# A change to a kernel

A Trainium2 kernel in raw Bass. Each change is traced through the code before it is run; then its result is given, and at the end why.

## The inputs

The reference program's inputs, by name, type and shape:

~~~text
L0_attn_x: float32 [4, 1024, 128]
L0_attn_log_A_diag: float32 [128, 16]
L0_attn_B_w: float32 [16, 128]
L0_attn_C_w: float32 [128, 16]
L0_attn_D_vec: float32 [128]
L0_ffn_ln1_w: float32 [128]
L0_ffn_ln1_b: float32 [128]
L0_ffn_ln2_w: float32 [128]
L0_ffn_ln2_b: float32 [128]
L0_ffn_conv_w: float32 [128, 1, 3]
L0_ffn_attn_w: float32 [128, 384]
L0_ffn_proj_w: float32 [128, 128]
L0_ffn_router_w: float32 [128, 4]
L0_ffn_expert_wv: float32 [4, 128, 1024]
L0_ffn_expert_proj: float32 [4, 512, 128]
~~~

## The kernel

This version passes the check below. Parts that the changes do not touch are left out, as marked.

~~~python
from contextlib import ExitStack
import numpy as np
import concourse.bass as bass
from concourse import mybir
F32 = mybir.dt.float32
BF16 = mybir.dt.bfloat16
U32 = mybir.dt.uint32
ALU = mybir.AluOpType
ACT = mybir.ActivationFunctionType
AX_X = mybir.AxisListType.X
P = 128
NB = 4
T = 1024
D = 128
S = 16
CH = 8
# ... lines 17 to 19 left out
HG = 4
KT = T // P
NE = 4
# ... lines 23 to 32 stand in the diff
HIGH = 0xFFFFF000
RATE_MAX = 1e4
SCALE = float(1.0 / np.sqrt(np.float32(HD)))
# ... lines 36 to 39 left out
C_SIN = C_COS + T
C_DS = C_SIN + T
# ... lines 42 to 45 left out
C_ONE = C_CM + CH
C_LOW = C_ONE + P
C_K = C_LOW + P
C_TI = C_K + NB * KT
C_ER = C_TI + TILES
C_P = C_ER + NE
C_ID = C_P + 1
C_IDZ = C_ID + NB * CH
C_ALL = C_IDZ + 2 * NE
def constants():
# ... lines 56 to 58 left out
    for a in range(2):
        row = 64 * a + n % 64
# ... lines 61 to 85 left out
class Chain:
    def __init__(self, eng, sem):
        self.eng, self.sem, self.base, self.n = eng, sem, 0, 0
    def done(self, ins):
        ins.then_inc(self.sem, 1)
        self.n += 1
    def sync(self):
        self.eng.wait_ge(self.sem, self.base + self.n)
    def link(self, ins):
        self.done(ins)
        self.sync()
# ... lines 97 to 106 left out
    for half in range(2):
# ... lines 108 to 114 left out
EXPU = exp_units()
def place(n, heads, h):
    return h % 2, (h - heads[0]) // 2 * n
def rows(h, k):
# ... lines 119 to 122 left out
def layer_kernel(nc, const, x, log_a, b_w, c_w, d_vec, ln1_w, ln1_b, ln2_w, ln2_b, conv_w,
                 attn_w, proj_w, router_w, expert_wv, expert_proj, out):
    ctx = ExitStack()
    with ctx:
        def sb(name, shape, dt=F32):
            return ctx.enter_context(nc.sbuf_tensor(name, shape, dt))
        def sem(name):
            return ctx.enter_context(nc.semaphore(name))
        cst = sb("cst", [P, C_COS])
        small = sb("small", [P, C_ALL - C_DS])
        def con(at, n):
            return small[:, at - C_DS:at - C_DS + n]
# ... lines 135 to 143 left out
        vecs = sb("vecs", [P, 8])
        x1 = sb("x1", [P, NB, CH, D])
        v_all = sb("v_all", [P, NB, KT, NH, VC])
        o_all = sb("o_all", [P, NB, KT, D])
        eps_t = sb("eps_t", [P, 1])
# ... lines 149 to 170 left out
        ra.at = max(ra.at, region + 8 * 4 * T * 2)
# ... lines 172 to 198 left out
        rb = Region()
        qs, ks = [], []
        for g in range(HG):
            qs.append(rb(f"qs{g}", [P, 2, T], F32R))
            ks.append(rb(f"ks{g}", [P, 2, T], F32R))
        vs = [rb(f"vs{g}", [P, KT, 4, VW]) for g in range(2)]
        pT = [rb(f"pT{n}", [P, T]) for n in range(4)]
        oT = [rb(f"oT{n}", [P, 512]) for n in range(2)]
        mx = [rb(f"mx{n}", [P, 2, 2, KT]) for n in range(2)]
        mxb = [rb(f"mxb{n}", [P, 2, 2, 4]) for n in range(2)]
# ... lines 209 to 220 stand in the diff
        scc = [rc(f"scc{u}", [P, 2, CH]) for u in range(2)]
        lmax = rc("lmax", [P, CH])
        pick = rc("pick", [P, CH, NE])
# ... lines 224 to 228 left out
        rank = rc("rank", [P, CH])
        count = rc("count", [P, NE])
        zero8 = rc("zero8", [P, CH])
# ... lines 232 to 238 stand in the diff
        jump_e = rc("jump_e", [P, NE])
        past = rc("past", [P, TILES, NE])
        past_j = rc("past_j", [P, TILES, NE])
# ... lines 242 to 265 stand in the diff
        s_set_act = sem("setup_act")
        s_set_dve = sem("setup_dve")
        s_set_pool = sem("setup_pool")
# ... lines 269 to 313 left out
        s_otr = sem("o_transposed")
        s_oca = sem("o_turned")
# ... lines 316 to 323 stand in the diff
        s_lg = sem("logits_ready")
# ... lines 325 to 361 stand in the diff
        MROW = 16 * 2
        HALF0 = sum(1 for e in EXPU if e[0] == 0)
# ... lines 364 to 379 left out
        PLACE = {p: i for i, p in enumerate(PLACES)}
# ... lines 381 to 384 left out
        AT_P = (2, 12, 23, 33)
        AT_Z = (7, 18, 29, 38)
        AT_L = (9, 20, 31, 39)
# ... lines 388 to 397 stand in the diff
            for r in range(2):
                for c in range(2):
# ... lines 400 to 405 left out
                if not first:
                    eng.dma_start(qs[g][64 * r + KR:64 * r + KM, :, :].bitcast(F32),
                                  zero2[:, :].unsqueeze(1).broadcast_to([2, 2, T])).then_inc(s_stage[g], 16)
        @block.sync
        def _(sp):
# ... lines 411 to 456 left out
            def load_experts(two):
                for e in two:
                    sp.dma_start(w_exp[:, e, 0:2 * DFF], expert_wv[e]).then_inc(s_experts, 16)
                    sp.dma_start(w_exp[:, e, 2 * DFF:WE].rearrange("p (f d) -> p f d", d=D),
# ... lines 461 to 479 left out
            sp.dma_start(h_sorted[NE * REGION:ROWS, :].rearrange("(e p) d -> p e d", p=P),
                         zrow[:, NE:2 * NE, :]).then_inc(s_zero, 16)
            sp.wait_ge(s_plan, 1)
# ... lines 483 to 519 stand in the diff
            def tp(out_, in_, k=P):
                return nc.tensor.transpose(out_, in_, ident[0:k, 0:k])
            pe.sem_inc(s_mr, MR_CREDIT)
            pe.sem_inc(s_ex, EX_CREDIT)
            for u in range(2):
                pe.sem_inc(s_vc[u], VC_CREDIT)
                pe.sem_inc(s_rope[u], ROPE_CREDIT)
            pe.sem_inc(s_oc, OC_CREDIT)
            pe.wait_ge(s_params, 16 * 8)
            tp(ps[:, 0, 0:S], bw_s[:, :], S).then_inc(s_set_pe, 1)
            pe.wait_ge(s_set_dve, 1)
            tp(ps[:, 1, 0:P], a_rep[:, :, :].rearrange("d j s -> d (j s)"))
            tp(ps[:, 1, P:2 * P], c_rep[:, :, :].rearrange("d j s -> d (j s)"))
            tp(ps[:, 2, 0:G], lg_g[:, :], G)
            tp(ps[:, 2, G:2 * G], cw_g[:, :], G).then_inc(s_set_pe, 1)
            pe.wait_ge(s_set_dve, 2)
            with pe.Fori(0, 2) as i:
                for u in range(2):
                    pe.wait_ge(s_x[u], 16 * i + 16)
                    pe.wait_ge(s_vc[u], i + VC_CREDIT)
                    for r in range(CH):
                        last = tp(ps[:, 4 * u + r // 4, (r % 4) * P:(r % 4 + 1) * P], xt[u][:, r, :])
# ... lines 542 to 645 left out
            def exp_unit(n, g, idx):
                half, j, q0, nq, heads = EXPU[idx]
# ... lines 648 to 665 left out
            def weigh(n, par, idx):
                half, j, q0, nq, heads = EXPU[idx]
# ... lines 668 to 672 left out
                if j == 0:
                    pe.wait_ge(s_oc, 2 * n + half + OC_CREDIT)
# ... lines 675 to 683 left out
            def turn_max(n, par, bank):
                pe.wait_ge(s_mg, n + 1)
                pe.sem_inc(s_mgr, 1)
                tp(ps[0:64, bank, 0:P], mxs[par][:, :, :, :, :].rearrange("p r j s t -> p (r j s t)")).then_inc(s_mt, 1)
            def turn_out(n, half, bank=5):
                pe.wait_ge(s_oc, 2 * n + half + 1 + OC_CREDIT)
# ... lines 690 to 704 left out
            def turn_o(b):
# ... lines 706 to 710 left out
                elif b < NB - 1:
                    pe.wait_ge(s_x2, b)
# ... lines 713 to 796 left out
            pe.wait_ge(s_experts, 16 * 2 * NE)
            pe.wait_ge(s_on, 2 * 4 * NB)
# ... lines 799 to 856 stand in the diff
            for u in range(2):
                act.sem_inc(s_stored[u], STORED_CREDIT)
            act.sem_inc(s_pv, PV_CREDIT)
            for g in range(HG):
                act.sem_inc(s_stage[g], STAGE_CREDIT)
            act.sem_inc(s_ot, OT_CREDIT)
            act.wait_ge(s_params, 16 * 8)
            A(lg_d[:, :], lg_d[:, :], ACT.Exp)
            A(lg_g[:, :], lg_g[:, :], ACT.Exp).then_inc(s_set_act, 1)
            act.wait_ge(s_set_dve, 2)
            A(pu[:, :], aT[:, :], ACT.Exp, scale=small[:, C_PU - C_DS:C_PU - C_DS + 1])
            for r in range(CH):
                at = C_PI - C_DS + r
                A(pi[:, r, :], aT[:, :], ACT.Exp, scale=small[:, at:at + 1])
                last = A(ph[:, r, :], aG[:, :], ACT.Exp, scale=-float(r + 1))
# ... lines 872 to 874 left out
            for i in range(2):
                for u in range(2):
                    act.wait_ge(s_xtr[u], i + 1)
                    A(xT[u][:, 0:4, :], ps[:, 4 * u, :].rearrange("p (r c) -> p r c", c=P),
                      ACT.Copy).then_inc(s_xTa[u], 1)
                for u in range(2):
                    for m in range(2):
                        act.wait_ge(s_var[u], 2 * i + m + 1)
                        src = mv[u][:, :, 1] if m == 0 else sc[u][:, 3, :]
                        A(sc[u][:, 4 * m, :], src, ACT.Sqrt, bias=eps_t[:, 0:1]).then_inc(s_sd[u], 1)
                    act.wait_ge(s_hzt[u], i + 1)
                    slots = hT[u][:, 2:T + 2].rearrange("c (p r) -> c r p", r=CH)
# ... lines 887 to 891 left out
                if i == 1:
                    for g in range(HG):
                        A(qs[g][:, :, :], cos[:, :].unsqueeze(1).broadcast_to([P, 2, T]), ACT.Identity, scale=0.0)
                        A(ks[g][:, :, :], cos[:, :].unsqueeze(1).broadcast_to([P, 2, T]), ACT.Identity, scale=0.0,
                          bias=con(C_ONE, 1)).then_inc(s_clear, 1)
                        if g == 0:
# ... lines 898 to 900 left out
                            stage(act, 0, 0, first=True)
                for u in range(2):
                    act.wait_ge(s_v[u], i + 1)
                    for h in range(2):
                        last = A(v_all[:, 2 * i + u, 4 * h:4 * h + 4, :, 0:HD],
                                 ps[:, 4 * u + h, :].rearrange("p (t h d) -> p t h d", t=4, d=HD), ACT.Copy)
                    last.then_inc(s_vc[u], 1)
            def negate_max(n, bank, first=False):
                act.wait_ge(s_mt, n + 1)
                if not first:
                    act.wait_ge(s_mrow, MROW * n)
                A(m_neg[:, :], ps[0:64, bank, 0:P], ACT.Copy, scale=-1.0).then_inc(s_mn, 1)
            def copy_out(n, half):
                units = HALF0 if half == 0 else NEU
                act.wait_ge(s_pv, NEU * n + units + PV_CREDIT)
                act.wait_ge(s_ot, 2 * n + half - 1 + OT_CREDIT)
                A(oT[half][:, :], ps[:, 4, :], ACT.Copy).then_inc(s_oc, 1)
            def beside(at):
                for b in range(NB):
                    if at == AT_O[b] + 1:
                        if b == 0:
                            act.wait_ge(s_es, NEU * (4 * NB - 2))
                        act.wait_ge(s_otr, b + 1)
# ... lines 924 to 932 stand in the diff
                          bias=vecs[:, 3:4]).then_inc(s_h2, 1)
            def exp_unit(n, k):
                half, j, q0, nq, heads = EXPU[k]
# ... lines 936 to 939 left out
                A(pT[k % 4][:, 0:w].rearrange("p (r q) -> p r q", r=2), ps[:, pair:pair + 2, 0:w // 2],
                  ACT.Exp, scale=SCALE).then_inc(s_ex, 1)
# ... lines 942 to 957 left out
            step(4 * NB, at=0)
            step(4 * NB + 1, head=False, at=NEU)
# ... lines 960 to 1010 stand in the diff
            chain = Chain(dve, s_dve)
            for u in range(2):
                dve.sem_inc(s_low[u], LOW_CREDIT)
            def merge_halves(to, stats, tmp):
                m0, m1, v0, v1 = (stats[:, :, c] for c in (1, 4, 2, 5))
                V.tensor_tensor(tmp[:, 0, :], m0, m1, ALU.add)
                V.tensor_tensor(tmp[:, 1, :], m0, m1, ALU.subtract)
                chain.link(V.tensor_tensor(tmp[:, 2, :], v0, v1, ALU.add))
                V.tensor_scalar(to[:, :, 0], tmp[:, 0, :], 0.5, None, ALU.mult)
                chain.link(V.scalar_tensor_tensor(out=tmp[:, 3, :], in0=tmp[:, 1, :], scalar=0.25,
                                                  in1=tmp[:, 1, :], op0=ALU.mult, op1=ALU.mult))
                return V.scalar_tensor_tensor(out=to[:, :, 1], in0=tmp[:, 2, :], scalar=1.0 / D,
                                              in1=tmp[:, 3, :], op0=ALU.mult, op1=ALU.add)
            V.memset(eps_t[:, :], EPS)
# ... lines 1025 to 1031 left out
            V.tensor_scalar(d_one[:, :], d_one[:, :], 1.0, None, ALU.add)
            V.tensor_copy(c_rep[:, :, :], cw_d[:, :].unsqueeze(1).broadcast_to([P, CH, S]))
# ... lines 1034 to 1062 left out
            base = chain.n
            with dve.Fori(0, 2) as i:
# ... lines 1065 to 1081 left out
                def first_moments(u):
# ... lines 1083 to 1086 left out
                    merge_halves(mv[u], st[u], hv[u]).then_inc(s_var[u], 1)
                def normalise_mixed(u):
# ... lines 1089 to 1099 left out
                    V.reciprocal(sc[u][:, 5, :], sc[u][:, 4, :]).then_inc(s_x1[u], 1)
                def convolve(u):
                    dve.wait_ge(s_hT[u], i + 1)
                    for k in range(3):
                        if k == 0:
                            ins = V.tensor_scalar(hc[u][:, :], hT[u][:, 0:T], vecs[:, 4:5], None, ALU.mult)
                        else:
                            ins = V.scalar_tensor_tensor(out=hc[u][:, :], in0=hT[u][:, k:T + k],
# ... lines 1108 to 1111 left out
                        else:
                            ins.then_inc(s_hc[u], 1)
                def turn(u, k):
# ... lines 1115 to 1120 left out
                    V.tensor_tensor(tq[k][:, :], tq[k][:, :], tr[k][:, :], ALU.add).then_inc(s_sum[k], 1)
# ... lines 1122 to 1144 left out
            def combine(n, par):
                dve.wait_ge(s_mr, NMU * (n + 1) + MR_CREDIT)
                chain.link(V.tensor_tensor(mx[par][:, :, :, 4:8], mx[par][:, :, :, 4:8], mxb[par][:, :, :, :], ALU.max))
                high, low = mxs[par][:, :, 0, :, :], mxs[par][:, :, 1, :, :]
                chain.link(V.tensor_scalar(high.bitcast(U32), mx[par][:, :, :, :].bitcast(U32), HIGH, None,
                                           ALU.bitwise_and))
                V.tensor_tensor(low, mx[par][:, :, :, :], high, ALU.subtract).then_inc(s_mg, 1)
            def normalise(n, b, eg, half, bank=5):
                dve.wait_ge(s_ot, 2 * n + half + 1 + OT_CREDIT)
                o = ps[:, bank, :].rearrange("p (t h d) -> p t h d", t=4, h=4)
                chain.link(V.reciprocal(rden[half][:, :, :], o[:, :, :, HD]))
                dst = o_all[:, b, 4 * half:4 * half + 4, 32 * eg:32 * eg + 32].rearrange(
                    "p t (h d) -> p t h d", d=HD)
                V.tensor_tensor(dst, o[:, :, :, 0:HD], rden[half][:, :, :].unsqueeze(3).broadcast_to([P, 4, 4, HD]),
                                ALU.mult).then_inc(s_on, 1)
            def step(n, g, b, tail=True):
# ... lines 1161 to 1165 left out
                        normalise(n - 2, b, (g + 2) % 4, 0, ring_bank(n, OUT_0))
                    if idx == AFTER_1 and tail:
                        normalise(n - 2, b, (g + 2) % 4, 1, ring_bank(n, OUT_1))
# ... lines 1169 to 1185 stand in the diff
            def add_and_normalise(b):
                u = b % 2
                dve.wait_ge(s_pj, b + 1)
                if b == 0:
                    V.memset(zero8[:, :], 0.0)
                    V.memset(count[:, :], 0.0)
                if b > 1:
                    dve.wait_ge(s_acc, b - 1)
# ... lines 1194 to 1206 stand in the diff
                lg = ps[:, BANK_L[b], 0:CH * NE].rearrange("p (r e) -> p r e", e=NE)
                chain.link(V.tensor_reduce(lmax[:, :], lg, AX_X, ALU.max))
                chain.link(V.tensor_tensor(pick[:, :, :], lg, lmax[:, :].unsqueeze(2).broadcast_to([P, CH, NE]),
                                           ALU.is_ge))
                chain.link(V.tensor_scalar(left[:, :], pick[:, :, 0], -1.0, 1.0, ALU.mult, ALU.add))
                for e in range(1, NE):
                    chain.link(V.tensor_tensor(pick[:, :, e], pick[:, :, e], left[:, :], ALU.mult))
                    if e < NE - 1:
                        chain.link(V.tensor_tensor(left[:, :], left[:, :], pick[:, :, e], ALU.subtract))
                V.tensor_reduce(rowc[:, :], pick[:, :, :].rearrange("p r e -> p e r"), AX_X, ALU.add
                                ).then_inc(s_rc, 1)
                for e in range(NE):
                    last = V.tensor_tensor_scan(incl[:, :, e], pick[:, :, e], zero8[:, :], 0.0, ALU.add, ALU.add)
                chain.link(last)
            def choose_rows(b):
                dve.wait_ge(s_rp, b + 1)
                chain.link(V.tensor_tensor(offs[:, :], ps[:, BANK_R[b], 0:NE], count[:, :], ALU.add))
                V.tensor_tensor(count[:, :], ps[:, BANK_R[b], NE:2 * NE], count[:, :], ALU.add)
                chain.link(V.tensor_tensor(offs[:, :], offs[:, :], con(C_ER, NE), ALU.add))
                chain.link(V.tensor_tensor(incl[:, :, :], incl[:, :, :],
                                           offs[:, :].unsqueeze(1).broadcast_to([P, CH, NE]), ALU.add))
                chain.link(V.tensor_tensor(incl[:, :, :], incl[:, :, :], pick[:, :, :], ALU.mult))
                chain.link(V.tensor_reduce(rank[:, :], incl[:, :, :], AX_X, ALU.add))
                V.tensor_copy(dest[:, b, :], rank[:, :]).then_inc(s_dest, 1)
            for at in range(AT_END):
# ... lines 1232 to 1234 left out
                for b in range(NB):
                    if at == AT_P[b]:
                        add_and_normalise(b)
                    if at == AT_L[b]:
                        pick_experts(b)
                    if at == AT_R[b]:
# ... lines 1241 to 1247 stand in the diff
            chain.link(V.tensor_scalar(offs[:, :], count[:, :], con(C_P, 1), None, ALU.add))
            V.tensor_reduce(tiles_e[:, :], above[:, :, :], AX_X, ALU.add)
            chain.link(V.tensor_tensor(last_row[:, :], offs[:, :], con(C_ER, NE), ALU.add))
            chain.link(V.tensor_scalar(tail[:, :], last_row[:, :], 1.0, None, ALU.add))
            chain.link(V.tensor_copy(cum_e[:, :], tiles_e[:, :]))
            for e in range(1, NE):
                chain.link(V.tensor_tensor(cum_e[:, e:e + 1], cum_e[:, e:e + 1], cum_e[:, e - 1:e], ALU.add))
            V.tensor_scalar(jump_e[:, :], tiles_e[:, :], -float(P), float(REGION), ALU.mult, ALU.add)
            chain.link(V.tensor_tensor(past[:, :, :], con(C_TI, TILES).unsqueeze(2).broadcast_to([P, TILES, NE]),
                                       cum_e[:, :].unsqueeze(1).broadcast_to([P, TILES, NE]), ALU.is_ge))
            chain.link(V.tensor_tensor(past_j[:, :, :], past[:, :, :],
                                       jump_e[:, :].unsqueeze(1).broadcast_to([P, TILES, NE]), ALU.mult))
            V.tensor_reduce(tile_f[:, 0, :], past[:, :, :], AX_X, ALU.add)
            chain.link(V.tensor_reduce(tile_f[:, 1, :], past_j[:, :, :], AX_X, ALU.add))
# ... lines 1262 to 1316 stand in the diff
                w = w_qkv[:, k * D:(k + 1) * D].rearrange("c (g s r a d) -> c g s r a d", s=2, r=2, a=2, d=HD // 2)
                f = w_qk[:, k * D:(k + 1) * D].rearrange("c (g r a d s) -> c g r a d s", s=2, r=2, a=2, d=HD // 2)
                o = w_rot[:, k * D:(k + 1) * D].rearrange("c (g r a d s) -> c g r a d s", s=2, r=2, a=2, d=HD // 2)
                for s in range(2):
                    for a in range(2):
                        G_.tensor_copy(f[:, :, :, a, :, s], w[:, :, s, :, a, :])
                        G_.tensor_copy(o[:, :, :, a, :, s], w[:, :, s, :, 1 - a, :])
            pool.wait_ge(s_set_act, 2)
            G_.tensor_copy(decay[:, :, :], ph[:, CH - 1, :].unsqueeze(2).broadcast_to([P, G, P])
                           ).then_inc(s_pool, 1)
            pool.wait_ge(s_pool, 2)
            G_.memset(decay[:, :, 0:1], 0.0).then_inc(s_set_pool, 1)
            with pool.Fori(0, 2) as i:
                for u in range(2):
                    pool.wait_ge(s_xtr[u], i + 1)
                    G_.tensor_tensor(xt[u][:, :, :], xt[u][:, :, :], d_one[:, :].unsqueeze(1).broadcast_to([P, CH, D]),
                                     ALU.mult).then_inc(s_xd[u], 1)
                for u in range(2):
                    pool.wait_ge(s_x1[u], i + 1)
                    G_.tensor_tensor(hz[u][:, :, :], x1[:, 2 * i + u, :, :],
                                     sc[u][:, 5, :].unsqueeze(2).broadcast_to([P, CH, D]), ALU.mult
                                     ).then_inc(s_hz[u], 1)
                for u in range(2):
                    m = 2 * i + u
                    for k in range(2):
                        pool.wait_ge(s_high[k], m + 1)
                        G_.tensor_tensor(part[k][1][:, :], tq[k][:, :], part[k][0][:, :], ALU.subtract
# ... lines 1344 to 1347 left out
            for n in range(2):
                G_.memset(vs[n][:, :, :, :].rearrange("p t h c -> p (t h c)"), 0.0).then_inc(s_vclear, 1)
            def values(n, b, g):
                pool.wait_ge(s_vclear, 2)
                G_.tensor_copy(vs[g % 2][:, :, :, 0:VC], v_all[:, b, :, 4 * g:4 * g + 4, :]
                               ).then_inc(s_vst, 1)
            for n in range(4 * NB):
                if n > 1:
# ... lines 1356 to 1391 stand in the diff
_OUTS = [((NB, T, D), "float32")]
def kernel(**inputs):
# ... lines 1394 to 1399 left out
    for name, a in [("constants", constants())] + [(n, inputs[n]) for n in _INS]:
        a = _np.ascontiguousarray(a)
        arrays[f"in_{name}_dram"] = a
        args.append(nc.dram_tensor(f"in_{name}_dram", a.shape, _mybir.dt.from_np(a.dtype), kind="ExternalInput").ap())
    for i, (shape, dtype) in enumerate(_OUTS):
        dt = _mybir.dt.from_np(_np.dtype(dtype))
        args.append(nc.dram_tensor(f"out_{i}_dram", shape, dt, kind="ExternalOutput").ap())
# ... lines 1407 to 1409 left out
~~~

## The check

Each version is built for the chip and then run in the instruction-level simulator with its race detector on. The run must end, and the outputs must be finite and agree with the reference within bounds. A version can fail by a data race, a semaphore race, a deadlock, NaN or inf, wrong values, a read of memory that it has not written, or a refusal by the build. The simulator fills memory that was never written with NaN and refuses most reads of bytes that still belong to an earlier tile.

## Change 1, to the kernel above

~~~diff
--- before.py
+++ after.py
@@ -23,10 +23,12 @@
 DFF = 512
 FT = DFF // P
 EPS = 1e-5
-TILES = NB * KT + NE
+TILES = NB * KT + NE - 1
+SLOTS = 16
 REGION = NB * T + P
 ROWS = NE * REGION + NE * P
-DI = D + 1
+DR = 2 * D + 1
+ROOT_START = float(0xDF3759DF)
 WE = 2 * DFF + FT * D
 MASKED = -1e30
 F32R = mybir.dt.float32r
@@ -209,12 +211,13 @@
         mxs = [rb(f"mxs{n}", [P, 2, 2, 2, KT]) for n in range(2)]
         m_neg = rb("m_neg", [64, P])
         rden = [rb(f"rden{n}", [P, 4, 4]) for n in range(2)]
+        w_exp_at = rb.at
         w_exp = rb("w_exp", [P, NE, WE])
+        zz = [rb(f"zz{u}", [P, CH, DR]) for u in range(2)]
         rc = Region()
         turned_c = [rc(f"turned_c{u}", [P, T]) for u in range(2)]
         x2 = [rc(f"x2{u}", [P, CH, D]) for u in range(2)]
         table_c = rc("table_c", [P, 2])
-        zz = [rc(f"zz{u}", [P, CH, DI]) for u in range(2)]
         stc = [rc(f"stc{u}", [P, CH, 6]) for u in range(2)]
         mvc = [rc(f"mvc{u}", [P, CH, 2]) for u in range(2)]
         hvc = [rc(f"hvc{u}", [P, 4, CH]) for u in range(2)]
@@ -232,7 +235,7 @@
         dest = rc("dest", [P, NB, CH], U32)
         assert rc.at <= region + 4 * 4 * T * 2
         tail = rc("tail", [P, NE], U32)
-        zrow = rc("zrow", [P, 2 * NE, DI])
+        zrow = rc("zrow", [P, 2 * NE, DR])
         above = rc("above", [P, NE, NB * KT])
         tiles_e = rc("tiles_e", [P, NE])
         cum_e = rc("cum_e", [P, NE])
@@ -242,24 +245,27 @@
         tile_f = rc("tile_f", [P, 2, TILES])
         tile_expert = rc("tile_expert", [P, TILES], U32)
         tile_row = rc("tile_row", [P, TILES], U32)
-        h_row = [rc(f"h_row{k}", [P, DI]) for k in range(4)]
+        h_row = [rc(f"h_row{k}", [P, DR]) for k in range(SLOTS)]
+        sum_row = rc("sum_row", [P, SLOTS, D])
+        st_row = rc("st_row", [P, SLOTS, 6])
+        mv_row = rc("mv_row", [P, SLOTS, 2])
+        root_row = rc("root_row", [P, SLOTS])
+        half_row = rc("half_row", [P, SLOTS])
+        try_row = rc("try_row", [P, SLOTS])
         hT_t = [rc(f"hT_t{k}", [P, P]) for k in range(2)]
         gate = [rc(f"gate{k}", [P, DFF]) for k in range(2)]
         act_v = [rc(f"act_v{k}", [P, DFF]) for k in range(2)]
         act_T = [rc(f"act_T{k}", [P, FT, P]) for k in range(2)]
         y_row = [rc(f"y_row{k}", [P, D]) for k in range(4)]
-        y_id = [rc(f"y_id{k}", [P, 1], U32) for k in range(4)]
-        yg = rc("yg", [P, NB, CH, D])
-        assert rc.at <= rb.at - 4 * NE * WE
+        assert rc.at <= w_exp_at
         ps = ctx.enter_context(nc.psum_tensor("ps", [P, 8, 512], F32))
         def banks(a, n):
             return ps[:, a:a + n, :].rearrange("p a c -> p (a c)")
         q_parts = nc.dram_tensor("q_parts", (NB, HG, 2, 2, HD, 2, T), F32, kind="Internal").ap()
         k_parts = nc.dram_tensor("k_parts", (NB, HG, 2, 2, HD, 2, T), F32, kind="Internal").ap()
-        h_sorted = nc.dram_tensor("h_sorted", (ROWS, DI), F32, kind="Internal").ap()
-        y_rows = nc.dram_tensor("y_rows", (NB * T + 2 * NE * P, D), F32, kind="Internal").ap()
+        h_sorted = nc.dram_tensor("h_sorted", (ROWS, DR), F32, kind="Internal").ap()
         x_v = x.rearrange("b (p r) d -> b p r d", r=CH)
-        out_v = out.rearrange("b (p r) d -> b p r d", r=CH)
+        out_rows = out.rearrange("b t d -> (b t) d")
         s_params = sem("params_loaded")
         s_weights = sem("weights_loaded")
         s_experts = sem("experts_loaded")
@@ -316,8 +322,6 @@
         s_pj = sem("projected")
         s_x2 = sem("x2_ready")
         s_acc = sem("x1_x2_summed")
-        s_varc = sem("variance2_ready")
-        s_sdc = sem("deviation2_ready")
         s_zz = sem("zz_ready")
         s_zt = sem("zz_transposed")
         s_h2 = sem("h2_turned")
@@ -325,37 +329,29 @@
         s_rc = sem("rows_counted")
         s_rp = sem("ranks_ready")
         s_dest = sem("rows_chosen")
-        s_varf = [sem(f"variance3_ready{u}") for u in range(2)]
-        s_sdf = [sem(f"deviation3_ready{u}") for u in range(2)]
         s_scat = [sem(f"tokens_scattered{u}") for u in range(2)]
         s_plan = sem("tiles_planned")
         s_tail = sem("tails_cleared")
         s_zrow = sem("zeros_ready")
-        s_ysc = sem("expert_out_released")
-        s_id = sem("token_numbers_kept")
         s_aT = sem("activations_transposed")
         s_aTc = sem("activations_turned")
         s_zero = sem("spare_rows_cleared")
-        s_hrow = [sem(f"tokens_loaded{k}") for k in range(4)]
+        s_hrow = [sem(f"tokens_loaded{k}") for k in range(SLOTS)]
         s_tT = sem("tokens_transposed")
         s_hTt = sem("tokens_turned")
+        s_mom = sem("row_moments_ready")
+        s_root = sem("row_roots_ready")
+        s_row = sem("rows_normalised")
         s_gv = sem("gate_value_ready")
         s_sg = sem("gate_silu_ready")
         s_av = sem("activations_ready")
         s_yy = sem("expert_out_ready")
         s_yr = sem("expert_out_copied")
-        s_yst = [sem(f"expert_out_stored{k}") for k in range(4)]
-        s_yg = [sem(f"expert_out_loaded{u}") for u in range(2)]
-        s_fin = [sem(f"sum_ready{u}") for u in range(2)]
-        s_res = [sem(f"result_ready{u}") for u in range(2)]
-        s_nb = [sem(f"shift_ready{u}") for u in range(2)]
-        s_resa = [sem(f"result_ready_act{u}") for u in range(2)]
-        s_out = [sem(f"result_stored{u}") for u in range(2)]
+        s_yst = [sem(f"expert_out_stored{k}") for k in range(SLOTS)]
         block = ctx.enter_context(nc.Block())
         VC_CREDIT = ROPE_CREDIT = LOW_CREDIT = 1
         STORED_CREDIT = 16
         MR_CREDIT, EX_CREDIT, PV_CREDIT, OC_CREDIT, OT_CREDIT = 2, 2, 4, 1, 2
-        OUT_CREDIT, RES_CREDIT = 16, 1
         NMU, NEU = len(MAXU), len(EXPU)
         STAGE = 16 * 14
         STAGE_CREDIT = 16 * 2
@@ -388,10 +384,12 @@
         AT_R = (11, 22, 34, 40)
         AT_END = 41
         BANK_O, BANK_P, BANK_L, BANK_R = (6, 6, 6, 0), (6, 6, 6, 2), (6, 6, 6, 4), (7, 7, 7, 5)
-        def tile_turn(k, slot):
-            if isinstance(k, int):
-                return 16 * (k // 4 + 1)
-            return 4 * (k - slot) + 16
+        GROUPS = [range(k, k + 4) for k in range(0, TILES - 3, 4)]
+        GROUPS = GROUPS + [range(GROUPS[-1].stop, TILES)]
+        ROOT_STEPS = 13
+        GROUP_OF = {k: i for i, t in enumerate(GROUPS) for k in t}
+        def loaded(k):
+            return 16 * (k // SLOTS + 1)
         def stage(eng, b, g, first=False):
             q_g = q_parts[b].rearrange("g r j d s t -> g r (j d) (s t)")
             k_g = k_parts[b].rearrange("g r j d s t -> g r j d (s t)")
@@ -483,37 +481,19 @@
             for e in range(NE):
                 row = sp.value_load(tail[0:1, e:e + 1], min_val=0, max_val=ROWS - P)
                 sp.dma_start(h_sorted[bass.ds(row, P), :], zrow[:, e, :]).then_inc(s_tail, 16)
-            rows = [sp.value_load(tile_row[0:1, k:k + 1], min_val=0, max_val=ROWS - P) for k in range(4)]
             sp.wait_ge(s_zero, 16)
             sp.wait_ge(s_tail, 16 * NE)
             for u in range(2):
                 sp.wait_ge(s_scat[u], 16 * 2 * CH)
-            for k in range(4):
-                sp.dma_start(h_row[k][:, :], h_sorted[bass.ds(rows[k], P), :]).then_inc(s_hrow[k], 16)
-            def load_tile(k, slot):
-                sp.wait_ge(s_tT, k - 3)
-                sp.wait_ge(s_id, k - 3)
-                row = sp.value_load(tile_row[0:1, bass.ds(k, 1)], min_val=0, max_val=ROWS - P)
-                sp.dma_start(h_row[slot][:, :], h_sorted[bass.ds(row, P), :]).then_inc(s_hrow[slot], 16)
-            with sp.Fori(1, TILES // 4) as m:
-                for j in range(4):
-                    load_tile(4 * m + j, j)
-            for k in range(4):
-                sp.wait_ge(s_yst[k], tile_turn(TILES - 4 + k, k))
-            for i in range(2):
-                for u in range(2):
-                    b = 2 * i + u
-                    if i > 0:
-                        sp.wait_ge(s_yg[u], 16 * i)
-                    sp.dma_start(yg[:, b, :, :], y_rows[b * T:(b + 1) * T, :].rearrange("(p r) d -> p r d", r=CH)
-                                 ).then_inc(s_yg[u], 16)
-            with sp.Fori(0, 2) as i:
-                for u in range(2):
-                    sp.wait_ge(s_res[u], i + 1 + RES_CREDIT)
-                    sp.wait_ge(s_resa[u], i + 1 + RES_CREDIT)
-                    sp.dma_start(out_v[2 * i + u], zz[u][:, :, 0:D]).then_inc(s_out[u], 16)
-            for u in range(2):
-                sp.wait_ge(s_out[u], 32 + OUT_CREDIT)
+            for k in range(TILES):
+                row = sp.value_load(tile_row[0:1, k:k + 1], min_val=0, max_val=ROWS - P)
+                if k >= SLOTS:
+                    sp.wait_ge(s_tT, k - SLOTS + 1)
+                    sp.wait_ge(s_yr, k - SLOTS + 1)
+                    sp.wait_ge(s_yst[k % SLOTS], loaded(k - SLOTS))
+                sp.dma_start(h_row[k % SLOTS][:, :], h_sorted[bass.ds(row, P), :]).then_inc(s_hrow[k % SLOTS], 16)
+            for k in range(TILES - SLOTS, TILES):
+                sp.wait_ge(s_yst[k % SLOTS], loaded(k))
         @block.tensor
         def _(pe):
             mm = nc.tensor.matmul
@@ -799,58 +779,48 @@
             pe.wait_ge(s_dest, NB)
             HBANK, YBANK = 6, 7
             def expert(k):
-                return pe.value_load(tile_expert[0:1, bass.ds(k, 1)], min_val=0, max_val=NE - 1)
-            def turn_tile(k, s4):
-                pe.wait_ge(s_hrow[s4], tile_turn(k, s4))
-                if not isinstance(k, int) or k > 0:
+                return pe.value_load(tile_expert[0:1, k:k + 1], min_val=0, max_val=NE - 1)
+            def turn_tile(k):
+                pe.wait_ge(s_hrow[k % SLOTS], loaded(k))
+                if k > 0:
                     pe.wait_ge(s_hTt, k)
-                tp(ps[:, HBANK, 0:P], h_row[s4][:, 0:D]).then_inc(s_tT, 1)
-            def up(k, s2, first=False):
-                e = expert(k)
+                tp(ps[:, HBANK, 0:P], h_row[k % SLOTS][:, 0:D]).then_inc(s_tT, 1)
+            def up(k):
+                e, s2 = expert(k), k % 2
                 pe.wait_ge(s_hTt, k + 1)
-                if not first:
+                if k > 1:
                     pe.wait_ge(s_av, k - 1)
                 for v in range(2):
                     mm(ps[:, 2 * s2 + v, :], hT_t[s2][:, :], w_exp[:, e, v * DFF:(v + 1) * DFF],
                        start=True, stop=True).then_inc(s_gv, 1)
-            def turn_activations(k, s2, first=False):
+            def turn_activations(k):
+                s2 = k % 2
                 pe.wait_ge(s_av, k + 1)
-                if not first:
+                if k > 1:
                     pe.wait_ge(s_aTc, k - 1)
                 for f in range(FT):
                     last = tp(ps[:, 4 + s2, f * P:(f + 1) * P], act_v[s2][:, f * P:(f + 1) * P])
                 last.then_inc(s_aT, 1)
-            def down(k, s2, first=False):
+            def down(k):
                 e = expert(k)
                 pe.wait_ge(s_aTc, k + 1)
-                if not first:
+                if k > 0:
                     pe.wait_ge(s_yr, k)
                 for f in range(FT):
                     at = 2 * DFF + f * D
-                    last = mm(ps[:, YBANK, 0:D], act_T[s2][:, f, :], w_exp[:, e, at:at + D],
+                    last = mm(ps[:, YBANK, 0:D], act_T[k % 2][:, f, :], w_exp[:, e, at:at + D],
                               start=(f == 0), stop=(f == FT - 1))
                 last.then_inc(s_yy, 1)
-            def work(k, j, start=4):
-                up(k, j % 2, first=(start < 2))
-                turn_tile(k + 1, (j + 1) % 4)
-                if start > 0:
-                    turn_activations(k - 1, (j + 1) % 2, first=(start < 3))
-                if start > 1:
-                    down(k - 2, j % 2, first=(start < 3))
-            turn_tile(0, 0)
-            for k in range(4):
-                work(k, k, k)
-            with pe.Fori(1, TILES // 4 - 1) as m:
-                for j in range(4):
-                    work(4 * m + j, j)
-            for j in range(3):
-                work(TILES - 4 + j, j)
-            up(TILES - 1, 1)
-            turn_activations(TILES - 2, 0)
-            down(TILES - 3, 1)
-            turn_activations(TILES - 1, 1)
-            down(TILES - 2, 0)
-            down(TILES - 1, 1)
+            turn_tile(0)
+            for k in range(TILES + 2):
+                if k < TILES:
+                    up(k)
+                if k + 1 < TILES:
+                    turn_tile(k + 1)
+                if 0 < k <= TILES:
+                    turn_activations(k - 1)
+                if k > 1:
+                    down(k - 2)
         @block.scalar
         def _(act):
             A = nc.scalar.activation
@@ -924,9 +894,6 @@
                         if b > 1:
                             act.wait_ge(s_lg, b - 1)
                         A(turned_c[b % 2][:, :], banks(BANK_O[b], 2), ACT.Copy).then_inc(s_oca, 1)
-                    if at == AT_P[b] + 4:
-                        act.wait_ge(s_varc, b + 1)
-                        A(scc[b % 2][:, 0, :], mvc[b % 2][:, :, 1], ACT.Sqrt, bias=eps_t[:, 0:1]).then_inc(s_sdc, 1)
                     if at == AT_Z[b] + 1:
                         act.wait_ge(s_zt, b + 1)
                         A(turned_c[b % 2][:, :], banks(BANK_O[b], 2), ACT.Identity, scale=vecs[:, 2:3],
@@ -960,51 +927,32 @@
             copy_out(4 * NB - 1, 1)
             for at in range(LAST, AT_END + 1):
                 beside(at)
-            def turned(k, s2, first=False):
+            def turned(k):
                 act.wait_ge(s_tT, k + 1)
-                if not first:
+                if k > 1:
                     act.wait_ge(s_gv, 2 * (k - 1))
-                A(hT_t[s2][:, :], ps[:, 6, 0:P], ACT.Identity, scale=vecs[:, 2:3], bias=vecs[:, 3:4]
+                A(hT_t[k % 2][:, :], ps[:, 6, 0:P], ACT.Identity, scale=vecs[:, 2:3], bias=vecs[:, 3:4]
                   ).then_inc(s_hTt, 1)
-            def silu(k, s2, first=False):
+            def silu(k):
                 act.wait_ge(s_gv, 2 * k + 1)
-                if not first:
+                if k > 1:
                     act.wait_ge(s_av, k - 1)
-                A(gate[s2][:, :], ps[:, 2 * s2, :], ACT.Silu).then_inc(s_sg, 1)
-            def activations_turned(k, s2, first=False):
+                A(gate[k % 2][:, :], ps[:, 2 * (k % 2), :], ACT.Silu).then_inc(s_sg, 1)
+            def activations_turned(k):
                 act.wait_ge(s_aT, k + 1)
-                if not first:
+                if k > 1:
                     act.wait_ge(s_yy, k - 1)
-                A(act_T[s2][:, :, :].rearrange("p f t -> p (f t)"), ps[:, 4 + s2, :], ACT.Copy
+                A(act_T[k % 2][:, :, :].rearrange("p f t -> p (f t)"), ps[:, 4 + k % 2, :], ACT.Copy
                   ).then_inc(s_aTc, 1)
-            def work(k, j, start=4):
-                silu(k, j % 2, first=(start < 2))
-                turned(k + 1, (j + 1) % 2, first=(start < 1))
-                if start > 0:
-                    activations_turned(k - 1, (j + 1) % 2, first=(start < 3))
             A(table_c[:, 0:1], eps_t[:, 0:1], ACT.Silu)
-            turned(0, 0, first=True)
-            for k in range(4):
-                work(k, k, k)
-            with act.Fori(1, TILES // 4 - 1) as m:
-                for j in range(4):
-                    work(4 * m + j, j)
-            for j in range(3):
-                work(TILES - 4 + j, j)
-            silu(TILES - 1, 1)
-            activations_turned(TILES - 2, 0)
-            activations_turned(TILES - 1, 1)
-            A(table_c[:, 1:2], eps_t[:, 0:1], ACT.Sqrt)
-            with act.Fori(0, 2) as i:
-                for u in range(2):
-                    act.wait_ge(s_varf[u], i + 1)
-                    A(scc[u][:, 0, :], mvc[u][:, :, 1], ACT.Sqrt, bias=eps_t[:, 0:1]).then_inc(s_sdf[u], 1)
-                    act.wait_ge(s_nb[u], i + 1)
-                    act.wait_ge(s_out[u], 16 * i + OUT_CREDIT)
-                    for r in range(CH // 2, CH):
-                        last = A(zz[u][:, r, 0:D], x2[u][:, r, :], ACT.Identity, scale=scc[u][:, 1, r:r + 1],
-                                 bias=hvc[u][:, 0, r:r + 1])
-                    last.then_inc(s_resa[u], 1)
+            turned(0)
+            for k in range(TILES + 1):
+                if k < TILES:
+                    silu(k)
+                if k + 1 < TILES:
+                    turned(k + 1)
+                if k > 0:
+                    activations_turned(k - 1)
         @block.vector
         def _(dve):
             V = nc.vector
@@ -1169,17 +1117,23 @@
                 combine(n, g % 2)
             for n in range(4 * NB):
                 step(n, n % HG, (n - 2) // HG, tail=(n > 1))
-            def moments(u, signal):
+            def inverse_root(y, var, half, t):
+                chain.link(V.tensor_scalar(half, var, EPS, None, ALU.add))
+                chain.link(V.tensor_scalar(y.bitcast(U32), half.bitcast(U32), 1, None, ALU.logical_shift_right))
+                V.tensor_scalar(half, half, 0.5, None, ALU.mult)
+                chain.link(V.tensor_scalar(y.bitcast(U32), y.bitcast(U32), -1.0, ROOT_START, ALU.mult, ALU.add))
+                for _ in range(3):
+                    chain.link(V.tensor_tensor(t, y, y, ALU.mult))
+                    chain.link(V.tensor_tensor(t, t, half, ALU.mult))
+                    chain.link(V.scalar_tensor_tensor(out=y, in0=t, scalar=1.5, in1=y, op0=ALU.subtract, op1=ALU.mult))
+            def moments(u):
                 for r in range(CH):
                     last = V.bn_stats(stc[u][:, r, :], x2[u][:, r, :])
                 chain.link(last)
-                merge_halves(mvc[u], stc[u], hvc[u]).then_inc(signal, 1)
-            def normal(u, signal, slots=CH):
-                chain.link(V.reciprocal(scc[u][:, 1, :], scc[u][:, 0, :]))
-                if slots < CH:
-                    V.scalar_tensor_tensor(out=hvc[u][:, 0, :], in0=mvc[u][:, :, 0], scalar=-1.0,
-                                           in1=scc[u][:, 1, :], op0=ALU.mult, op1=ALU.mult).then_inc(s_nb[u], 1)
-                for r in range(slots):
+                chain.link(merge_halves(mvc[u], stc[u], hvc[u]))
+            def normal(u, signal):
+                inverse_root(scc[u][:, 1, :], mvc[u][:, :, 1], hvc[u][:, 0, :], hvc[u][:, 1, :])
+                for r in range(CH):
                     last = V.tensor_scalar(zz[u][:, r, 0:D], x2[u][:, r, :], mvc[u][:, r, 0:1],
                                            scc[u][:, 1, r:r + 1], ALU.subtract, ALU.mult)
                 last.then_inc(signal, 1)
@@ -1194,13 +1148,11 @@
                 V.tensor_tensor(x2[u][:, :, :], x1[:, b, :, :],
                                 banks(BANK_P[b], 2).rearrange("p (r d) -> p r d", d=D), ALU.add).then_inc(s_x2, 1)
                 dve.wait_ge(s_x2, b + 1)
-                moments(u, s_varc)
+                moments(u)
                 if b > 1:
                     dve.wait_ge(s_scat[u], 16 * CH * (b // 2))
-                V.tensor_copy(zz[u][:, :, D:DI].bitcast(U32),
+                V.tensor_copy(zz[u][:, :, 2 * D:DR].bitcast(U32),
                               con(C_ID + b * CH, CH).unsqueeze(2))
-                dve.wait_ge(s_sdc, b + 1)
-                dve.wait_ge(s_varc, b + 1)
                 normal(u, s_zz)
             def pick_experts(b):
                 dve.wait_ge(s_lg, b + 1)
@@ -1241,7 +1193,7 @@
                         choose_rows(b)
                 if at == AT_R[2]:
                     chain.link(V.memset(zrow[:, :, :], 0.0))
-                    V.tensor_copy(zrow[:, :, D:DI].bitcast(U32), con(C_IDZ, 2 * NE).unsqueeze(2)
+                    V.tensor_copy(zrow[:, :, 2 * D:DR].bitcast(U32), con(C_IDZ, 2 * NE).unsqueeze(2)
                                   ).then_inc(s_zrow, 1)
             V.tensor_tensor(above[:, :, :], count[:, :].unsqueeze(2).broadcast_to([P, NE, NB * KT]),
                             con(C_K, NB * KT).unsqueeze(1).broadcast_to([P, NE, NB * KT]), ALU.is_gt)
@@ -1262,55 +1214,69 @@
             V.tensor_scalar(tile_expert[:, :], tile_f[:, 0, :], float(NE - 1), None, ALU.min)
             V.scalar_tensor_tensor(out=tile_row[:, :], in0=con(C_TI, TILES), scalar=float(P), in1=tile_f[:, 1, :],
                                    op0=ALU.mult, op1=ALU.add).then_inc(s_plan, 1)
-            def weigh_values(k, s2, first=False):
+            def weigh_values(k):
+                s2 = k % 2
                 dve.wait_ge(s_gv, 2 * k + 2)
                 dve.wait_ge(s_sg, k + 1)
-                if not first:
+                if k > 1:
                     dve.wait_ge(s_aT, k - 1)
                 V.tensor_tensor(act_v[s2][:, :], ps[:, 2 * s2 + 1, :], gate[s2][:, :], ALU.mult
                                 ).then_inc(s_av, 1)
-            def keep_numbers(k, s4, first=False):
-                dve.wait_ge(s_hrow[s4], tile_turn(k, s4))
-                if not first:
-                    dve.wait_ge(s_yst[s4], tile_turn(k, s4) - 16)
-                V.tensor_copy(y_id[s4][:, :], h_row[s4][:, D:DI].bitcast(U32)).then_inc(s_id, 1)
-            def copy_y(k, s4, first=False):
+            def add_residual(k):
+                slot = k % SLOTS
                 dve.wait_ge(s_yy, k + 1)
-                if not first:
-                    dve.wait_ge(s_yst[s4], tile_turn(k, s4) - 16)
-                V.tensor_copy(y_row[s4][:, :], ps[:, 7, 0:D]).then_inc(s_yr, 1)
-            for k in range(8):
-                weigh_values(k, k % 2, first=(k < 2))
-                keep_numbers(k, k % 4, first=(k < 4))
+                if k >= SLOTS:
+                    dve.wait_ge(s_row, k - SLOTS + 1)
+                V.tensor_tensor(sum_row[:, slot, :], ps[:, 7, 0:D], h_row[slot][:, D:2 * D], ALU.add
+                                ).then_inc(s_yr, 1)
+                dve.wait_ge(s_yr, k + 1)
+                chain.link(V.bn_stats(st_row[:, slot, :], sum_row[:, slot, :]))
+                V.bn_aggr(mv_row[:, slot, :], st_row[:, slot, :]).then_inc(s_mom, 1)
+            def root_step(group, i):
+                at = slice(group[0] % SLOTS, group[0] % SLOTS + len(group))
+                y, half, t = root_row[:, at], half_row[:, at], try_row[:, at]
+                if i == 0:
+                    dve.wait_ge(s_mom, group[-1] + 1)
+                    chain.link(V.tensor_scalar(half, mv_row[:, at, 1], EPS, None, ALU.add))
+                elif i == 1:
+                    chain.link(V.tensor_scalar(y.bitcast(U32), half.bitcast(U32), 1, None, ALU.logical_shift_right))
+                elif i == 2:
+                    chain.link(V.tensor_scalar(half, half, 0.5, None, ALU.mult))
+                elif i == 3:
+                    chain.link(V.tensor_scalar(y.bitcast(U32), y.bitcast(U32), -1.0, ROOT_START, ALU.mult, ALU.add))
+                elif i % 3 == 1:
+                    chain.link(V.tensor_tensor(t, y, y, ALU.mult))
+                elif i % 3 == 2:
+                    chain.link(V.tensor_tensor(t, t, half, ALU.mult))
+                else:
+                    ins = V.scalar_tensor_tensor(out=y, in0=t, scalar=1.5, in1=y, op0=ALU.subtract, op1=ALU.mult)
+                    if i < ROOT_STEPS - 1:
+                        chain.link(ins)
+                    else:
+                        ins.then_inc(s_root, 1)
+            def finish_row(k):
+                slot = k % SLOTS
+                dve.wait_ge(s_root, GROUP_OF[k] + 1)
+                V.tensor_scalar(sum_row[:, slot, :], sum_row[:, slot, :], mv_row[:, slot, 0:1],
+                                root_row[:, slot:slot + 1], ALU.subtract, ALU.mult).then_inc(s_row, 1)
+            steps = []
+            for k in range(TILES + 2):
+                if k < TILES:
+                    weigh_values(k)
                 if k > 1:
-                    copy_y(k - 2, (k - 2) % 4, first=(k - 2 < 4))
-            with dve.Fori(2, TILES // 4) as m:
-                for j in range(4):
-                    weigh_values(4 * m + j, j % 2)
-                    keep_numbers(4 * m + j, j)
-                    copy_y(4 * m + j - 2, (j + 2) % 4)
-            copy_y(TILES - 2, 2)
-            copy_y(TILES - 1, 3)
-            F_CHAIN = 8
-            base = chain.base + chain.n
-            with dve.Fori(0, 2) as i:
-                chain.base, chain.n = base + F_CHAIN * i, 0
-                for u in range(2):
-                    dve.wait_ge(s_resa[u], i + RES_CREDIT)
-                    dve.wait_ge(s_fin[u], i + 1)
-                    moments(u, s_varf[u])
-                    dve.wait_ge(s_out[u], 16 * i + OUT_CREDIT)
-                    dve.wait_ge(s_sdf[u], i + 1)
-                    dve.wait_ge(s_varf[u], i + 1)
-                    normal(u, s_res[u], CH // 2)
-                assert chain.n == F_CHAIN, chain.n
+                    add_residual(k - 2)
+                    for group, i in steps[:5]:
+                        root_step(group, i)
+                    steps = steps[5:]
+                    if k - 2 == GROUPS[GROUP_OF[k - 2]][-1]:
+                        steps += [(GROUPS[GROUP_OF[k - 2]], i) for i in range(ROOT_STEPS)]
+            for group, i in steps:
+                root_step(group, i)
+            for k in GROUPS[-1]:
+                finish_row(k)
         @block.gpsimd
         def _(pool):
             G_ = nc.gpsimd
-            for u in range(2):
-                pool.sem_inc(s_out[u], OUT_CREDIT)
-                pool.sem_inc(s_res[u], RES_CREDIT)
-                pool.sem_inc(s_resa[u], RES_CREDIT)
             G_.memset(v_all[:, :, :, :, :].rearrange("p b t h c -> p (b t h c)"), 1.0).then_inc(s_pool, 1)
             pool.wait_ge(s_weights, 16 * 10)
             for k in range(2):
@@ -1356,36 +1322,34 @@
                     pool.wait_ge(s_pv, NEU * (n - 1) + PV_CREDIT)
                 values(n, n // HG, n % HG)
             for b in range(NB):
-                if b > 0:
-                    pool.wait_ge(s_x2, b)
-                    G_.tensor_tensor(x1[:, b - 1, :, :], x1[:, b - 1, :, :], x2[(b - 1) % 2][:, :, :], ALU.add
-                                     ).then_inc(s_acc, 1)
+                pool.wait_ge(s_x2, b + 1)
+                if b > 1:
+                    pool.wait_ge(s_scat[b % 2], 16 * CH * (b // 2))
+                G_.tensor_tensor(zz[b % 2][:, :, D:2 * D], x1[:, b, :, :], x2[b % 2][:, :, :], ALU.add
+                                 ).then_inc(s_acc, 1)
+                pool.wait_ge(s_acc, b + 1)
                 pool.wait_ge(s_dest, b + 1)
                 pool.wait_ge(s_zz, b + 1)
                 for r in range(CH):
                     G_.indirect_dma_start(
                         out=h_sorted, out_offset=bass.IndirectOffsetOnAxis(ap=dest[:, b, r:r + 1], axis=0),
                         in_=zz[b % 2][:, r, :], in_offset=None).then_inc(s_scat[b % 2], 16)
-            pool.wait_ge(s_x2, NB)
-            G_.tensor_tensor(x1[:, NB - 1, :, :], x1[:, NB - 1, :, :], x2[(NB - 1) % 2][:, :, :], ALU.add
-                             ).then_inc(s_acc, 1)
-            def scatter_tile(k, s4):
-                pool.wait_ge(s_id, k + 1)
-                pool.wait_ge(s_yr, k + 1)
-                pool.sem_inc(s_ysc, 1)
-                G_.indirect_dma_start(out=y_rows, out_offset=bass.IndirectOffsetOnAxis(ap=y_id[s4][:, 0:1], axis=0),
-                                      in_=y_row[s4][:, :], in_offset=None).then_inc(s_yst[s4], 16)
-            with pool.Fori(0, TILES // 4) as m:
-                for j in range(4):
-                    scatter_tile(4 * m + j, j)
-            pool.wait_ge(s_acc, NB)
-            with pool.Fori(0, 2) as i:
-                for u in range(2):
-                    pool.wait_ge(s_yg[u], 16 * (i + 1))
-                    pool.wait_ge(s_res[u], i + RES_CREDIT)
-                    pool.wait_ge(s_resa[u], i + RES_CREDIT)
-                    G_.tensor_tensor(x2[u][:, :, :], yg[:, 2 * i + u, :, :], x1[:, 2 * i + u, :, :], ALU.add
-                                     ).then_inc(s_fin[u], 1)
+            def finish_row(k):
+                slot = k % SLOTS
+                pool.wait_ge(s_root, GROUP_OF[k] + 1)
+                G_.tensor_scalar(sum_row[:, slot, :], sum_row[:, slot, :], mv_row[:, slot, 0:1],
+                                 root_row[:, slot:slot + 1], ALU.subtract, ALU.mult).then_inc(s_row, 1)
+            def scatter_tile(k):
+                slot = k % SLOTS
+                pool.wait_ge(s_row, k + 1)
+                G_.indirect_dma_start(out=out_rows,
+                                      out_offset=bass.IndirectOffsetOnAxis(ap=h_row[slot][:, 2 * D:DR].bitcast(U32), axis=0),
+                                      in_=sum_row[:, slot, :], in_offset=None, bounds_check=NB * T - 1,
+                                      oob_is_err=False).then_inc(s_yst[slot], 16)
+            for k in range(TILES):
+                if k not in GROUPS[-1]:
+                    finish_row(k)
+                scatter_tile(k)
 _INS = ["L0_attn_x", "L0_attn_log_A_diag", "L0_attn_B_w", "L0_attn_C_w", "L0_attn_D_vec", "L0_ffn_ln1_w",
         "L0_ffn_ln1_b", "L0_ffn_ln2_w", "L0_ffn_ln2_b", "L0_ffn_conv_w", "L0_ffn_attn_w", "L0_ffn_proj_w",
         "L0_ffn_router_w", "L0_ffn_expert_wv", "L0_ffn_expert_proj"]
~~~

### Trace

1. The diff in order.
   - Constants: `TILES` becomes 4*8+4-1 = 35; `SLOTS` 16; rows are `DR` = 257 words; `ROOT_START` added.
   - Regions: `zz` moves behind `w_exp`; `h_row` grows to 16 slots; `sum_row`, `st_row`, `mv_row`, `root_row`, `half_row`, `try_row` are added; `y_id`, `yg`, `y_rows` go.
   - Semaphores: `s_mom`, `s_root`, `s_row` added; `s_yst` and `s_hrow` become 16 each; the final-phase ones go.
   - `GROUPS`, `GROUP_OF`, `loaded` replace `tile_turn`.
   - SP: 35 unrolled loads; the final gather and store go.
   - PE and ACT: unrolled expert loops; banks 0-7 as before; the Sqrt activations of the second and final norms go.
   - DVE: `inverse_root`, `add_residual`, `root_step`, `finish_row` for the last group.
   - Pool: residual into `zz[..., D:2D]`, `finish_row` for the other tiles, scatter straight to `out_rows`.

2. Tile count. Do 35 tiles suffice? The counts sum to 4096, a multiple of 128, so four rounded-up counts need at most 32+3 = 35. `GROUPS` takes starts 0,4,...,28, then `range(32, 35)`. Group 8 uses slots 0..2. Every tile is covered.

3. Space. Does rc stay below `w_exp_at`? Before `w_exp`, rb holds 8*8192 for `qs`/`ks`, 16384 for `pT`, 4096 for `oT`, plus `vs` and small ones: over 86016 bytes. For rc: `turned_c` and `x2` 16384, `zrow` 8224, `h_row` 16448, `sum_row` 8192, gate/act_v/act_T 12288, `hT_t` 1024, `y_row` 2048, the rest a few KiB: roughly 69 KiB. The assert holds. The whole SBUF total cannot be formed, since the widths of `cst` and the start of `region` are left out; growth at the rb end is 16512 bytes, each `zz` being rounded up to a multiple of 64.

4. Root arithmetic. Is 0xDF3759DF a wrong constant, with the sign bit set? The seed is then a negative inverse root. Each step computes `(t - 1.5) * y`, which flips the sign. Three steps turn negative into positive. In `root_step`, i = 4..12 is also three rounds, i = 6, 9, 12 being the updates. The shifted word is below 2^31 and the sum near 3.2e9 fits U32. DVE computes in fp32, so the word is rounded to about 256, negligible against the seed's few percent. The shift is raw-bit and its immediate is a bit pattern, as the Trainium skill's page on DVE scalar operands says. Values close.

5. `inverse_root` hazards. `half` is read by the shift, which is linked, then rewritten; the following linked op comes before any read of `half`. `merge_halves` is now linked before `hvc[:, 0]` is overwritten. Closed.

6. `zz` and residual. Pool waits `s_x2 >= b+1`, and for b = 2, 3 `s_scat[b%2] >= 128`, then writes D:2D; DVE writes 0:D and 2D, then `s_zz`. Pool waits `s_acc`, `s_dest`, `s_zz` before scattering. All 257 columns have writers. `x2[u]` is overwritten at b = 2 only after `s_acc >= 1`. Closed.

7. Expert loop, slot reuse. Tile 16 loads `h_row[0]` after `s_tT >= 1`, `s_yr >= 1`, `s_yst[0] >= 16`. May DVE overwrite `sum_row[0]` at tile 16 while scatter 0 reads it? `add_residual(16)` waits for `s_yy >= 17`, which follows `s_hrow[0] >= 32`, whose load was issued after `s_yst[0] >= 16`. Ordered through the chain. `mv_row[0]` and `root_row[0:4]` are rewritten after `s_row >= 1` and `>= 4` respectively.

8. PSUM. `turn_tile(k)` waits `s_hTt >= k`; `down(k)` waits `s_yr >= k`, so bank 7 is free. `up(k)` waits `s_av >= k-1`, the last reader of banks 2*s2 and 2*s2+1; gate's reader precedes it by `s_sg`. Closed.

9. Progress. Can the 16-slot ring stall? Group 0 is queued at loop trip k = 5; five steps per trip finish it at k = 8. Tile 16 is needed near trip 15. Group 4 is queued at trip 21 and ends at 24; tile 34 needs scatter 18. The ring moves. SP's last waits: tiles 19..31 need 32, tiles 32..34 need 48, which match three scatters on slots 0..2 and two on the others.

10. `s_row`. Who increments it? Pool: `G_.tensor_scalar(sum_row...)...then_inc(s_row, 1)` for tiles 0..31 (`if k not in GROUPS[-1]`). DVE: `for k in GROUPS[-1]: finish_row(k)`, tiles 32, 33, 34, on the same semaphore. Who waits? Pool's `pool.wait_ge(s_row, k + 1)` in `scatter_tile`, and DVE's `wait_ge(s_row, k - SLOTS + 1)`. Does anything hold DVE's three increments until Pool's count is 32?

11. What DVE has waited for before `finish_row(32)`: `s_root >= 9`, its own increment after group 8; `s_mom >= 35`, its own; `add_residual(34)` with `s_row >= 19` and `s_yy >= 35`. The last implies tile 34 loaded, so `s_yst[2] >= 32`, which is scatter 18. Nothing there needs Pool's `finish_row(19)` or any later one, up to 31. `finish_row` on DVE waits only for `s_root`.

12. By hand near the end. Group 7 is queued at trip 33, gets five steps at trip 34, five at 35, three at 36, so `s_root` reaches 8 at trip 36. Group 8 is then queued and run after the loop: 13 small linked ops, then three increments. Meanwhile Pool must do finish 28, scatter 28, finish 29, scatter 29, and so on, each scatter's descriptors being generated by the Q7 cores. Take Pool at tile 29: it has done 29 increments (tiles 0..28). If DVE adds 3, `s_row` is 32, and `wait_ge(s_row, 30)` passes with `finish_row(29)` still in flight. The count means "tile 29 finished" only if all the increments that the wait counts are Pool's.

13. Could same-engine order save it? The wait exists because the scatter's DMA reads `sum_row[:, slot, :]` that the Pool instruction writes. The GPSIMD page says completion gates only what waits on the semaphore; issue order does not give it. So the wait can be met by DVE's increments instead of Pool's, and the scatter of tiles 19..31 loses its producer edge. A data consequence, if any, is an unfinished row sent out; the direct fault is the semaphore with two unordered incrementers.

14. Remaining places. Pool's `tensor_scalar` reads SBUF only. Spare-row ids, whose constants are left out, lie beyond the tokens if they follow the old `y_rows` size; `bounds_check=NB * T - 1` then drops them. Each token row of `out` is named once. `h_row`'s id column is ordered before the scatter through `s_yy` and the root.

15. Ranking. Arithmetic, slots, banks and progress close. The open one is `s_row`: Pool's waits for 20 to 32 can be met by increments of two engines with no ordering between them. That missing order is structural, independent of schedule, though an actual early pass depends on timing. The forecast is a semaphore race reported at `s_row`; the less likely alternatives are a pass if only an actual early pass counts, or the same fault named as a data race on `sum_row`.

Verdict before the run: it fails with a semaphore race (chance of passing: 22 in 100).

### Result

The version failed with a semaphore race.

~~~text
SemaphoreRace: DVE (I-13910) increments semaphore 219:rows_normalised from 30 to 31 and is not ordered after Pool (I-14270)'s wait for it >= 20, which can be met by Pool (I-14267) (incremented it to 20) and also by this update: on hardware the wait may pass after either.
~~~

## Trying a fix

Steps 10 to 13 found this fault: DVE's `finish_row` raises `s_row` (219) from 30 to 31, unordered against Pool's wait for 20. DVE must follow Pool's 32 increments; a wait before its last group supplies that at the source, without another semaphore.

~~~diff
--- before.py
+++ after.py
@@ -1273,4 +1273,5 @@
             for group, i in steps:
                 root_step(group, i)
+            dve.wait_ge(s_row, GROUPS[-1].start)
             for k in GROUPS[-1]:
                 finish_row(k)
~~~

`GROUPS[-1].start` is 32, a count that Pool alone reaches with tiles 0 to 31. DVE's increments to 33, 34 and 35 then follow every increment that Pool's earlier waits counted. Pool's first 32 finishes need `s_root` only up to 8, already given, so no cycle forms. The remaining risk is a value error or a fault in the last scatters that the stop hid; left-out constants leave some doubt, but a pass is likely. Chance of passing: 88 in 100.

The patched version passed the check.

The patched version passed, which confirms that `dve.wait_ge(s_row, GROUPS[-1].start)` removes the fault in this check; it was not run on a chip. It adds more order than the rows need: DVE's finishes of tiles 32 to 34 can no longer overlap Pool's of tiles 19 to 31. The split between the engines stays. The value error or late scatter fault that the forecast allowed for did not show.

## Why change 1 failed

The rule behind the message is this: a wait that one engine's increments can meet must not also be one that another engine's increment can meet, unless that increment is ordered after the wait or after the increments that the wait counted. The patch supplies the latter order.

Before the change `scatter_tile` waited on `s_id` and `s_yr`, each incremented by DVE alone.

Whether a chip would be harmed was not run. The Trainium skill's GPSIMD page says completion gates only what waits on the instruction's semaphore, so a wait met by DVE's increment does not show that Pool has finished normalising `sum_row` when the indirect DMA is issued. In the failing run a DVE increment did land before Pool's 32 were all in.

The trace in hindsight. The forecast was right. Steps 10 and 11 decided it: two engines increment `s_row`, and the last order DVE inherits is scatter 18, which puts the first exposed wait at 20. Step 12 has one wrong count, "13 small linked ops": twelve are linked, and the thirteenth is `ins.then_inc(s_root, 1)`. Step 15's range "20 to 32" is incomplete: 31 from Pool plus 3 from DVE make 34, so the waits for 33 and 34 can also be met with one Pool increment missing. Step 14 rests on left-out constants for the spare-row ids. The patched version kept the same arithmetic, slots and bounds and passed, which settles, for the check only, what steps 3 and 14 leave to left-out lines.

To carry over. When two engines increment the same semaphore, take each wait on it and ask of every increment that it does not count whether that increment is ordered after the wait, or after the increments that the wait counts. If it is ordered after neither, and the wait can also be met by it in place of a counted one, it races. Find the last wait that the second engine inherits to see where the exposure starts.
